# A change to a kernel

A Trainium2 kernel in raw Bass. Each change is traced through the code before it is run; then its result is given, and at the end why.

## The inputs

The reference program's inputs, by name, type and shape:

~~~text
x: float32 [32, 32, 512]
itok_B_0_23: int32 [32]
itok_B_0_2: int32 [32]
L0_cond_W: float32 [512, 512]
L0_cond_b: float32 [512]
L0_cond_lora_As: float32 [32, 512, 16]
L0_cond_lora_Bs: float32 [32, 16, 512]
L0_attn_Wq: float32 [512, 512]
L0_attn_Wk: float32 [512, 128]
L0_attn_Wv: float32 [512, 128]
L0_attn_Wo: float32 [512, 512]
L0_attn_cos: float32 [512, 16]
L0_attn_sin: float32 [512, 16]
L0_cond2_W: float32 [512, 512]
L0_cond2_lora_A: float32 [5, 512, 32]
L0_cond2_lora_B_w: float32 [512, 32]
L0_ffn_router_w: float32 [4, 512]
L0_ffn_A: float32 [4, 16, 512]
L0_ffn_B: float32 [4, 512, 16]
~~~

## The kernel

This version passes the check below. Parts that the changes do not touch are left out, as marked.

~~~python
from contextlib import ExitStack
import numpy as np
import concourse.bass as bass
from concourse import mybir
F32 = mybir.dt.float32
F32R = mybir.dt.float32r
I32 = mybir.dt.int32
ALU = mybir.AluOpType
ACT = mybir.ActivationFunctionType
AX = mybir.AxisListType
P = 128
B, T, D = 32, 32, 512
KT = D // P
G = 4
SEQ = B // G
TOK = SEQ * T
TT = TOK // P
HD, NG, PH = 16, 8, 4
R1, R2 = 16, 32
SLOTS, LABELS = 32, 5
E, R = 4, 16
EW = E * R + E
PAIRS = SEQ // 2
NEG = -3.0e38
STEPS = 9
POOL_SLOTS, ACT_SLOTS = 3, 1
C_ID, C_SEL, C_CAUSAL, C_KG, C_SLOT, C_LABEL, C_TRI, C_SIGN, C_N = 0, 128, 384, 416, 420, 428, 432, 464, 465
M_CS, M_BIAS, M_SMALL = 0, 2 * T, 2 * T + KT
M_N = M_SMALL + C_N - C_CAUSAL
W_RAT, W_BW, W_A2T, W_BT, W_N = 0, KT * EW, KT * EW + KT * P, KT * EW + KT * P + 2 * D, KT * EW + KT * P + 3 * D
def rope_rows():
    p = np.arange(P)
    return HD * (NG // 2 * (p // 64) + p % 32 // 8) + 8 * (p // 32 % 2) + p % 8
def shape_constants():
    c = np.zeros((P, C_N), np.float32)
# ... lines 36 to 44 left out
    for a in range(4):
        for half in range(2):
            for d in range(HD):
                c[HD * (a + 4 * half) + d, C_SEL + 64 * a + 32 * half + HD * (a % 2) + d] = 1
    return c
def program(nc, xt, xn, idt, wt, wq, wkv, wo, w2, mix_in, small_in, lA, lB, consts, out):
    ctx = ExitStack()
    with ctx:
        def sb(name, shape, dt=F32):
            return ctx.enter_context(nc.sbuf_tensor(name, shape, dt))
        def sem(name):
            return ctx.enter_context(nc.semaphore(name))
        K = sb("K", [P, C_CAUSAL])
# ... lines 58 to 61 left out
        WT = [sb(f"WT{i}", [P, KT, D], F32R) for i in "hl"]
        Wqn = sb("Wqn", [P, KT, D])
        Wq = [sb(f"Wq{i}", [P, KT, PH, P], F32R) for i in "hl"]
        Wkv = [sb(f"Wkv{i}", [P, KT, 2, P], F32R) for i in "hl"]
        Won = Wqn
        Wo = [sb(f"Wo{i}", [P, PH, D], F32R) for i in "hl"]
        BT = [sb("BTh", [P, D], F32R),
              sb("BTl", [P, D], F32R)]
        RL = sb("RL", [P, LABELS, KT, EW])
        RS = sb("RS", [P, SEQ, KT, EW])
        xF = [sb(f"xF{i}", [P, KT, TOK]) for i in range(3)]
        xT = [sb(f"xT{i}", [P, KT, TOK], F32R) for i in "hl"]
        A1 = [sb(f"A1{i}", [P, SEQ, R1, KT]) for i in range(2)]
        B1 = [sb(f"B1{i}", [P, D]) for i in range(2)]
        hT = sb("hT", [P, TOK])
        yS = [sb(f"yT{i}", [P, KT, TOK], F32R) for i in "hl"]
        qx = sb("qx", [P, PH, TOK])
        kx = sb("kx", [P, TOK])
        kv = sb("kv", [P, 2, TOK])
        qkc = sb("qkc", [P, PH + 1, TOK])
        qks = sb("qks", [P, PH + 1, TOK])
        sin2 = sb("sin2", [P, T])
        qr = sb("qr", [P, SEQ, PH, T])
        kr = sb("kr", [P, TOK])
        Kbd = sb("Kbd", [P, SEQ, NG // 2, T])
        Vbd = sb("Vbd", [P, SEQ, 2, 2 * HD])
# ... lines 88 to 93 left out
        PT = sb("PT", [P, 2, 4, P])
# ... lines 95 to 100 left out
        RAT = early[:, W_RAT:W_BW].rearrange("p (c n) -> p c n", c=KT)
# ... lines 102 to 116 left out
        mg = sb("mg", [P, TT, 2, E * R])
        mgT = sb("mgT", [P, TT, P], F32R)
        bank = [ctx.enter_context(nc.psum_tensor(f"bank{i}", [P, 512], F32)) for i in range(8)]
        FR, SMALL, SC, YB, ZB, XB = bank[0:2], bank[2], bank[3:5], bank[5], bank[6], bank[7]
        d_ids, d_K, d_mix, d_kv, d_o, d_w2, d_small, d_bt, d_xres, d_rs, d_slot_pool, d_slot_act, d_out_act, fin_act = map(
            sem, "d_ids d_K d_mix d_kv d_o d_w2 d_small d_bt d_xres d_rs d_slot_pool d_slot_act d_out_act fin_act".split())
        d_W = [sem(f"d_W{k}") for k in range(KT)]
        d_q = [sem(f"d_q{k}") for k in range(2)]
        d_x = [[sem(f"d_x{i}{h}") for h in range(2)] for i in range(3)]
        d_out = [sem(f"d_out{i}") for i in range(2)]
        d_slot = [sem(f"d_slot{i}") for i in range(2)]
        W2R_ps, W2R_sb, C4_ps, C4_sb, RL_ps, RL_sb, BT_h, zeroed, signed, blank = map(
            sem, "W2R_ps W2R_sb C4_ps C4_sb RL_ps RL_sb BT_h zeroed signed blank".split())
        WT_h, WT_l, Wq_h, Wq_l, Wkv_h, Wkv_l, Wo_h, Wo_l, BT_l, xT_h, xT_l, yT_h, yT_l, cT_l = map(
            sem, "WT_h WT_l Wq_h Wq_l Wkv_h Wkv_l Wo_h Wo_l BT_l xT_h xT_l yT_h yT_l cT_l".split())
        h_ps, h_sb, y_half, y_ps, q_ps, q_sb, kv_ps, kv_sb, kx_sb, k_sin, q_sin, k_cos, q_cos = map(
            sem, "h_ps h_sb y_half y_ps q_ps q_sb kv_ps kv_sb kx_sb k_sin q_sin k_cos q_cos".split())
        k_rope, q_rope, kbd_sb, vs_ps, vbd_sb = map(sem, "k_rope q_rope kbd_sb vs_ps vbd_sb".split())
        sc_ps, masked, maxed, shifted, exped, summed, recip, normed, pt_ps, pt_sb, ctx_ps, ctx_sb = map(
            sem, "sc_ps masked maxed shifted exped summed recip normed pt_ps pt_sb ctx_ps ctx_sb".split())
        wo_ps, x1_sb, x1T_ps, x1T_sb, mid_ps, mid_sb = map(
            sem, "wo_ps x1_sb x1T_ps x1T_sb mid_ps mid_sb".split())
        g_step, g_exp, g_mid, mgT_ps, mgT_h, mgT_l, dl_ps, fin_sb = map(
            sem, "g_step g_exp g_mid mgT_ps mgT_h mgT_l dl_ps fin_sb".split())
        ident = K[:, C_ID:C_ID + P]
        COS, SIN = mix[:, M_CS:M_CS + T], mix[:, M_CS + T:M_CS + 2 * T]
        bias = mix[:, M_BIAS:M_BIAS + KT]
        def small(col, n):
            return mix[:, M_SMALL + col - C_CAUSAL:M_SMALL + col - C_CAUSAL + n]
        def flat(ap):
            return ap.rearrange("p a b -> p (a b)")
        def load_slots(eng, g, seqs, arrived):
            for s in seqs:
                slot = eng.value_load(ids[0:1, 0, g * SEQ + s:g * SEQ + s + 1], min_val=0, max_val=SLOTS - 1)
                eng.dma_start(A1[g % 2][:, s].rearrange("p r k -> p (r k)"),
                              lA[bass.ds(slot, 1)].rearrange("a p n -> p (a n)")).then_inc(arrived, 16)
                eng.dma_start(B1[g % 2][R1 * s:R1 * (s + 1), :],
                              lB[bass.ds(slot, 1)].rearrange("a r o -> (a r) o")).then_inc(arrived, 16)
        block = ctx.enter_context(nc.Block())
        @block.sync
        def _(sp):
            xf = xn.rearrange("(g t s) u d -> g t (s u) d", g=G, t=TT)
            def load_x_half(g, h):
                sp.dma_start(xF[g % 3][:, 2 * h:2 * h + 2], xt[g, :, 2 * h:2 * h + 2]).then_inc(d_x[g % 3][h], 16)
            def load_x(g):
                if g >= 3:
                    sp.wait_ge(x1_sb, TT * (g - 2))
                for h in range(2):
                    load_x_half(g, h)
            def load_labels(g):
                if g:
                    sp.wait_ge(mid_ps, TT * g)
                else:
                    sp.wait_ge(RL_sb, KT)
                    sp.wait_ge(BT_l, 1)
                for s in range(SEQ):
                    label = sp.value_load(ids[0:1, 1, g * SEQ + s:g * SEQ + s + 1], min_val=0, max_val=LABELS - 1)
                    sp.dma_start(RS[:, s].rearrange("p k n -> p (k n)"),
                                 RL[:, bass.ds(label, 1)].rearrange("p a k n -> p (a k n)")).then_inc(d_rs, 16)
            def load_xres():
                for t in range(TT):
                    sp.dma_start(xres[:, t, :], xf[G - 1, t]).then_inc(d_xres, 16)
            def next_slots(g):
                if g >= 2:
                    sp.wait_ge(h_ps, g - 1)
                    sp.wait_ge(y_ps, 2 * (g - 1))
                load_slots(sp, g, range(SEQ), d_slot[g % 2])
            def load_w(k):
                sp.dma_start(Wn[:, k], wt[k]).then_inc(d_W[k], 16)
            def load_ids():
                sp.dma_start(ids[:], idt).then_inc(d_ids, 16)
            def load_wq(i):
                sp.dma_start(Wqn[:, 2 * i:2 * i + 2], wq[:, 2 * i:2 * i + 2]).then_inc(d_q[i], 16)
            def load_constants():
                sp.dma_start(K[:], consts[:, 0:C_CAUSAL]).then_inc(d_K, 16)
            def load_mix():
                sp.dma_start(mix[:], mix_in).then_inc(d_mix, 16)
            def first_slots():
                sp.wait_ge(d_ids, 16)
                load_slots(sp, 0, range(POOL_SLOTS + ACT_SLOTS, SEQ), d_slot[0])
            def load_wkv():
                sp.wait_ge(d_q[0], 16)
                sp.dma_start(Wkvn, wkv).then_inc(d_kv, 16)
            def load_w2():
                sp.wait_ge(WT_l, KT)
                sp.dma_start(W2[:], w2).then_inc(d_w2, 16)
            def load_small():
                sp.dma_start(early[:, 0:W_BT], small_in[:, 0:W_BT]).then_inc(d_small, 16)
            def load_wo():
                sp.wait_ge(Wq_l, KT)
                sp.dma_start(Won[:], wo).then_inc(d_o, 16)
            def load_b():
                sp.dma_start(Btn, small_in[:, W_BT:W_N]).then_inc(d_bt, 16)
            def store_tile(g, t):
                sp.wait_ge(fin_sb, TT * g + t + 1)
                if g == G - 1 and t == 1:
                    sp.dma_start(out[g, :, D + D // 2:2 * D], x1[:, 1, 1, D // 2:D]).then_inc(d_out[1], 16)
                    return
                sp.dma_start(out[g, :, D * t:D * (t + 1)], x1[:, g % 2, t, :]).then_inc(d_out[g % 2], 16)
            load_ids()
# ... lines 217 to 250 left out
        def _(act):
            def load_w(k):
                act.dma_start(Wn[:, k], wt[k]).then_inc(d_W[k], 16)
            def load_wq(i):
                act.dma_start(Wqn[:, 2 * i:2 * i + 2], wq[:, 2 * i:2 * i + 2]).then_inc(d_q[i], 16)
            def first_slot():
                act.wait_ge(d_ids, 16)
                load_slots(act, 0, range(POOL_SLOTS, POOL_SLOTS + ACT_SLOTS), d_slot_act)
            def copy(dst, src):
                return nc.scalar.copy(dst, src)
            def load_exp():
                act.wait_ge(zeroed, 1)
                nc.scalar.activation(gs[:], gr[:], ACT.Exp)
            def x_high(g, h):
                act.wait_ge(d_x[g % 3][h], 16 * (g // 3 + 1))
                if g:
                    act.wait_ge(y_ps, 2 * g)
                copy(flat(xT[0][:, 2 * h:2 * h + 2]), flat(xF[g % 3][:, 2 * h:2 * h + 2])).then_inc(xT_h, 1)
            def w_high(k):
                act.wait_ge(d_W[k], 16)
                copy(WT[0][:, k], Wn[:, k]).then_inc(WT_h, 1)
            def wq_high(c):
                act.wait_ge(d_q[c // 2], 16)
                copy(flat(Wq[0][:, c]), Wqn[:, c]).then_inc(Wq_h, 1)
            def wkv_high(i):
                act.wait_ge(d_kv, 16)
                copy(Wkv[0][:, 2 * i:2 * i + 2], Wkvn[:, 2 * i:2 * i + 2]).then_inc(Wkv_h, 1)
            def wo_high(h):
                act.wait_ge(d_o, 16)
                copy(Wo[0][:, h], Won[:, h]).then_inc(Wo_h, 1)
            def y_high(g, h):
                if g == 0:
                    act.wait_ge(d_mix, 16)
                act.wait_ge(y_ps, 2 * g + h + 1)
                for c in (2 * h, 2 * h + 1):
                    nc.scalar.activation(yS[0][:, c, :], FR[h][:, (c % 2) * TOK:(c % 2 + 1) * TOK], ACT.Identity,
                                         bias=bias[:, c:c + 1]).then_inc(yT_h, 1)
            def swap(dst, src):
                for r in range(0, P, 32):
                    i = copy(dst[r:r + 32], src[r ^ 32:(r ^ 32) + 32])
                return i
            def q_swap(g, h):
                act.wait_ge(q_ps, 2 * g + h + 1)
                swap(flat(qx[:, 2 * h:2 * h + 2]), FR[h][:]).then_inc(q_sb, 1)
            def kv_copy(g):
                act.wait_ge(kv_ps, g + 1)
                copy(flat(kv[:]), SMALL[:]).then_inc(kv_sb, 1)
            def k_swap(g):
                swap(kx[:], SMALL[:, 0:TOK]).then_inc(kx_sb, 1)
            def v_copy(g):
                act.wait_ge(vs_ps, g + 1)
                copy(Vbd[:].rearrange("p s h n -> p (s h n)"), SMALL[:]).then_inc(vbd_sb, 1)
            def w2r_copy():
                act.wait_ge(W2R_ps, 1)
                copy(flat(W2R), YB[:, 0:KT * EW]).then_inc(W2R_sb, 1)
            def b_high():
                act.wait_ge(d_bt, 16)
                nc.scalar.mul(BT[0][:], Btn, 4.0).then_inc(BT_h, 1)
            def exp(g, j):
                act.wait_ge(shifted, PAIRS * g + j + 1)
                nc.scalar.activation(flat(ex[:, j]), flat(sm[:, j % 2]), ACT.Exp, scale=HD ** -0.5).then_inc(exped, 1)
            def pt_copy(g, j, src):
                act.wait_ge(pt_ps, PAIRS * g + j + 1)
                copy(flat(PT[:, j % 2]), src[:]).then_inc(pt_sb, 1)
            def ctx_high(g, r, src):
                act.wait_ge(ctx_ps, 2 * g + r + 1)
                copy(cT[0][:, :, 4 * r:4 * r + 4, :].rearrange("p h s t -> p s h t"),
                     src[:].rearrange("p (s h t) -> p s h t", s=4, h=PH)).then_inc(ctx_sb, 1)
            def x1_cols(src):
                act.wait_ge(x1T_ps, 1)
                copy(flat(x1T[:, 0]), src[:]).then_inc(x1T_sb, 1)
            def last_cols(half, src):
                act.wait_ge(x1T_ps, TT + half)
                copy(flat(x1T[:, 1, 2 * half:2 * half + 2]), src[:, 0:D // 2]).then_inc(x1T_sb, 1)
            def last_finish(src):
                act.wait_ge(dl_ps, TT * G)
                copy(x1[:, 1, 1, 0:D // 2], src[:, 0:D // 2]).then_inc(fin_act, 1)
                act.wait_ge(fin_act, 1)
                act.dma_start(out[G - 1, :, D:D + D // 2], x1[:, 1, 1, 0:D // 2]).then_inc(d_out_act, 16)
            def gate_exp(g, ts, n=0):
                act.wait_ge(g_step, STEPS * (g + n) + 4)
                nc.scalar.activation(flat(le[:, ts]), flat(lm[:, ts]), ACT.Exp).then_inc(g_exp, 1)
            def mgT_copy(g, ts, src):
                act.wait_ge(mgT_ps, TT * g + ts.stop)
                copy(mgT[:, ts], src[:, 2 * P:4 * P].rearrange("p (t n) -> p t n", t=TT)[:, ts]).then_inc(mgT_h, ts.stop - ts.start)
# ... lines 336 to 429 left out
            exp(3, 1)
            pt_copy(3, 0, FR[0])
            exp(3, 2)
            pt_copy(3, 1, FR[1])
            exp(3, 3)
            ctx_high(3, 0, ZB)
            pt_copy(3, 2, FR[0])
            pt_copy(3, 3, FR[1])
            ctx_high(3, 1, SMALL)
            gate_exp(2, slice(0, TT))
            x1_cols(SC[0])
            mgT_copy(2, slice(0, TT), XB)
            last_cols(0, FR[0])
            last_cols(1, FR[1])
            gate_exp(3, slice(0, 1))
            gate_exp(3, slice(1, 2), 1)
            mgT_copy(3, slice(0, 1), SC[0])
            mgT_copy(3, slice(1, 2), SC[1])
            last_finish(SMALL)
        @block.gpsimd
        def _(pool):
            def norm(g, j):
                pool.wait_ge(recip, PAIRS * g + j + 1)
                nc.gpsimd.tensor_tensor(ex[:, j], ex[:, j],
                                        ri[:, j, :, None].broadcast_to((P, 2 * NG, T)), ALU.mult).then_inc(normed, 1)
            def shift(g, j):
                pool.wait_ge(maxed, PAIRS * g + j + 1)
                nc.gpsimd.tensor_tensor(sm[:, j % 2], sm[:, j % 2], mx[:, j, :, None].broadcast_to((P, 2 * NG, T)),
                                        ALU.subtract).then_inc(shifted, 1)
            def k_times_cos(g):
                if g == 0:
                    pool.wait_ge(d_mix, 16)
                pool.wait_ge(kv_sb, g + 1)
                nc.gpsimd.tensor_tensor(qkc[:, PH].rearrange("p (s t) -> p s t", t=T), kv[:, 0].rearrange("p (s t) -> p s t", t=T),
                                        COS[:, None, :].broadcast_to((P, SEQ, T)), ALU.mult).then_inc(k_cos, 1)
            def k_times_sin(g):
                if g == 0:
                    pool.wait_ge(signed, 1)
                pool.wait_ge(kx_sb, g + 1)
                nc.gpsimd.tensor_tensor(qks[:, PH].rearrange("p (s t) -> p s t", t=T), kx[:].rearrange("p (s t) -> p s t", t=T),
                                        sin2[:, None, :].broadcast_to((P, SEQ, T)), ALU.mult).then_inc(k_sin, 1)
            def k_sum(g):
                pool.wait_ge(k_sin, g + 1)
                pool.wait_ge(k_cos, g + 1)
                nc.gpsimd.tensor_tensor(kr[:], qkc[:, PH], qks[:, PH], ALU.add).then_inc(k_rope, 1)
            def q_sum(g, h):
                pool.wait_ge(q_sin, 2 * g + h + 1)
                pool.wait_ge(q_cos, 2 * g + h + 1)
                s = slice(2 * h, 2 * h + 2)
                nc.gpsimd.tensor_tensor(qr[:, :, s, :].rearrange("p s h t -> p h s t"),
                                        qkc[:, s].rearrange("p h (s t) -> p h s t", t=T),
                                        qks[:, s].rearrange("p h (s t) -> p h s t", t=T), ALU.add).then_inc(q_rope, 1)
            def k_blocks(g, r):
                pool.wait_ge(k_rope, g + 1)
                nc.gpsimd.tensor_tensor(Kbd[:, 4 * r:4 * r + 4],
                                        kr[:, 4 * T * r:4 * T * (r + 1)].rearrange("p (s t) -> p s t", t=T)[:, :, None].broadcast_to((P, 4, NG // 2, T)),
                                        small(C_KG, NG // 2)[:, None, :, None].broadcast_to((P, 4, NG // 2, T)), ALU.mult).then_inc(kbd_sb, 1)
            def first_slots():
                pool.wait_ge(d_ids, 16)
                load_slots(pool, 0, range(POOL_SLOTS), d_slot_pool)
# ... lines 490 to 551 left out
        def _(dve):
            V = nc.vector
            def x_low(g, h):
                dve.wait_ge(xT_h, 2 * g + h + 1)
                V.tensor_tensor(flat(xT[1][:, 2 * h:2 * h + 2]), flat(xF[g % 3][:, 2 * h:2 * h + 2]),
                                flat(xT[0][:, 2 * h:2 * h + 2].bitcast(F32)), ALU.subtract).then_inc(xT_l, 1)
            def w_low(k):
                dve.wait_ge(WT_h, k + 1)
                V.tensor_tensor(WT[1][:, k], Wn[:, k], WT[0][:, k].bitcast(F32), ALU.subtract).then_inc(WT_l, 1)
            def y_low(g, h):
                dve.wait_ge(yT_h, KT * g + 2 * h + 2)
                for c in (2 * h, 2 * h + 1):
                    V.scalar_tensor_tensor(out=yS[1][:, c], in0=FR[h][:, (c % 2) * TOK:(c % 2 + 1) * TOK], scalar=bias[:, c:c + 1],
                                           in1=yS[0][:, c].bitcast(F32), op0=ALU.add, op1=ALU.subtract).then_inc(yT_l, 1)
            def wq_low(c):
                dve.wait_ge(Wq_h, c + 1)
                V.tensor_tensor(flat(Wq[1][:, c]), Wqn[:, c], flat(Wq[0][:, c].bitcast(F32)), ALU.subtract).then_inc(Wq_l, 1)
            def wkv_low(i):
                dve.wait_ge(Wkv_h, i + 1)
                V.tensor_tensor(Wkv[1][:, 2 * i:2 * i + 2], Wkvn[:, 2 * i:2 * i + 2], Wkv[0][:, 2 * i:2 * i + 2].bitcast(F32),
                                ALU.subtract).then_inc(Wkv_l, 1)
            def wo_low(h):
                dve.wait_ge(Wo_h, h + 1)
                V.tensor_tensor(Wo[1][:, h], Won[:, h], Wo[0][:, h].bitcast(F32), ALU.subtract).then_inc(Wo_l, 1)
            def sine_sign():
                dve.wait_ge(d_mix, 16)
                V.tensor_tensor(sin2[:], SIN, small(C_SIGN, 1).broadcast_to((P, T)), ALU.mult).then_inc(signed, 1)
            def c4_blocks():
                dve.wait_ge(C4_ps, 1)
                V.tensor_tensor(C4, XB[:, None, 0:EW].broadcast_to((P, 4, EW)),
                                small(C_LABEL, 4)[:, :, None].broadcast_to((P, 4, EW)), ALU.mult).then_inc(C4_sb, 1)
            def label_sum(k, src):
                dve.wait_ge(W2R_sb, 1)
                dve.wait_ge(RL_ps, k + 1)
                V.tensor_tensor(RL[:, :, k], src[:, 0:LABELS * EW].rearrange("p (l n) -> p l n", l=LABELS),
                                W2R[:, k, None].broadcast_to((P, LABELS, EW)), ALU.add).then_inc(RL_sb, 1)
            def b_low():
                dve.wait_ge(BT_h, 1)
                V.scalar_tensor_tensor(out=BT[1][:], in0=Btn, scalar=4.0, in1=BT[0][:].bitcast(F32),
                                       op0=ALU.mult, op1=ALU.subtract).then_inc(BT_l, 1)
            def ctx_low(g, r, src):
                dve.wait_ge(ctx_sb, 2 * g + r + 1)
                V.tensor_tensor(cT[1][:, :, 4 * r:4 * r + 4, :].rearrange("p h s t -> p s h t"),
                                src[:].rearrange("p (s h t) -> p s h t", s=4, h=PH),
                                cT[0][:, :, 4 * r:4 * r + 4, :].bitcast(F32).rearrange("p h s t -> p s h t"),
                                ALU.subtract).then_inc(cT_l, 1)
            def adapter_mask(g):
                if g == 0:
                    dve.wait_ge(d_mix, 16)
                dve.wait_ge(h_ps, g + 1)
                V.tensor_tensor(hT[:].rearrange("p (q e t) -> p q e t", e=2, t=T),
                                SMALL[:, 0:2 * T].rearrange("p (e t) -> p e t", e=2)[:, None].broadcast_to((P, SEQ // 2, 2, T)),
                                small(C_SLOT, SEQ).rearrange("p (q e) -> p q e", e=2)[:, :, :, None].broadcast_to((P, SEQ // 2, 2, T)),
                                ALU.mult).then_inc(h_sb, 1)
            def mask(g, j):
                dve.wait_ge(sc_ps, PAIRS * g + j + 1)
                if g or j >= 2:
                    dve.wait_ge(exped, PAIRS * g + j - 1)
                V.tensor_tensor(sm[:, j % 2], SC[j % 2][:].rearrange("p (a s) -> p a s", s=T),
                                small(C_CAUSAL, T)[:, None].broadcast_to((P, 2 * NG, T)), ALU.add).then_inc(masked, 1)
            def top(g, j):
                dve.wait_ge(masked, PAIRS * g + j + 1)
                V.tensor_reduce(mx[:, j], sm[:, j % 2], AX.X, ALU.max).then_inc(maxed, 1)
            def sums(g, j):
                dve.wait_ge(exped, PAIRS * g + j + 1)
                V.tensor_reduce(su[:, j], ex[:, j], AX.X, ALU.add).then_inc(summed, 1)
                dve.wait_ge(summed, PAIRS * g + j + 1)
                V.reciprocal(ri[:, j], su[:, j]).then_inc(recip, 1)
            def q_cosine(g, h):
                s = slice(2 * h, 2 * h + 2)
                dve.wait_ge(q_sb, 2 * g + h + 1)
                if g:
                    dve.wait_ge(q_rope, 2 * g)
                V.tensor_tensor(qkc[:, s].rearrange("p h (s t) -> p (h s) t", t=T), FR[h][:].rearrange("p (a t) -> p a t", t=T),
                                COS[:, None, :].broadcast_to((P, 2 * SEQ, T)), ALU.mult).then_inc(q_cos, 1)
            def q_sine(g, h):
                s = slice(2 * h, 2 * h + 2)
                dve.wait_ge(q_sb, 2 * g + h + 1)
                if g:
                    dve.wait_ge(q_rope, 2 * g)
                else:
                    dve.wait_ge(signed, 1)
                V.tensor_tensor(qks[:, s].rearrange("p h (s t) -> p (h s) t", t=T), qx[:, s].rearrange("p h (s t) -> p (h s) t", t=T),
                                sin2[:, None, :].broadcast_to((P, 2 * SEQ, T)), ALU.mult).then_inc(q_sin, 1)
            def residual(g, t, src):
                dve.wait_ge(wo_ps, TT * g + t + 1)
                if g >= 2:
                    dve.wait_ge(d_out[g % 2], 16 * TT * (g // 2))
                if g < G - 1:
                    V.tensor_tensor(x1[:, g % 2, t], src[:], flat(xF[g % 3][:, 2 * t:2 * t + 2]), ALU.add).then_inc(x1_sb, 1)
                else:
                    dve.wait_ge(d_xres, 16 * TT)
                    V.tensor_tensor(x1[:, g % 2, t], src[:], xres[:, t], ALU.add).then_inc(x1_sb, 1)
            def last_residual(half, src):
                dve.wait_ge(wo_ps, TT * G + half)
                cols = slice(D // 2 * half, D // 2 * (half + 1))
                V.tensor_tensor(x1[:, 1, 1, cols], src[:, 0:D // 2], xres[:, 1, cols], ALU.add).then_inc(x1_sb, 1)
            def gate_step(ins):
                ins.then_inc(g_step, 1)
            def gate_rank(g, ts, src, n=0):
                nt = ts.stop - ts.start
                dve.wait_ge(mid_ps, TT * g + ts.stop)
                V.tensor_copy(mid[:, ts], src[:, 0:2 * P].rearrange("p (t n) -> p t n", t=TT)[:, ts, 0:EW]).then_inc(mid_sb, 1)
                dve.wait_ge(mid_sb, g + n + 1)
                lg = mid[:, ts, E * R:EW]
                of_j, of_e = lg[:, :, None, :].broadcast_to((P, nt, E, E)), lg[:, :, :, None].broadcast_to((P, nt, E, E))
                gate_step(V.tensor_reduce(m1[:, ts], lg, AX.X, ALU.max))
                gate_step(V.tensor_tensor(above[:, ts, :, 0], of_j, of_e, ALU.is_ge))
                gate_step(V.tensor_tensor(above[:, ts, :, 1], of_j, of_e, ALU.is_gt))
                dve.wait_ge(g_step, STEPS * (g + n) + 1)
                gate_step(V.tensor_tensor(lm[:, ts], lg, m1[:, ts, None].broadcast_to((P, nt, E)), ALU.subtract))
                dve.wait_ge(g_step, STEPS * (g + n) + 3)
# ... lines 664 to 667 left out
            def gate_weigh(g, ts, n=0):
                dve.wait_ge(g_step, STEPS * (g + n) + 6)
                dve.wait_ge(g_exp, g + n + 1)
                gate_step(V.scalar_tensor_tensor(out=gw[:, ts], in0=rk[:, ts], scalar=1.5, in1=le[:, ts],
                                                 op0=ALU.is_lt, op1=ALU.mult))
                dve.wait_ge(g_step, STEPS * (g + n) + 7)
                gate_step(V.tensor_reduce(gs[:, ts], gw[:, ts], AX.X, ALU.add))
                dve.wait_ge(g_step, STEPS * (g + n) + 8)
                gate_step(V.reciprocal(gr[:, ts], gs[:, ts]))
            def gate_rows(g, t, n=0):
                dve.wait_ge(g_step, STEPS * (g + n) + 9)
                for i in range(2):
                    V.scalar_tensor_tensor(out=mg[:, t, i].rearrange("p (e r) -> p e r", e=E),
                                           in0=mid[:, t, 0:E * R].rearrange("p (e r) -> p e r", e=E), scalar=gr[:, t:t + 1],
                                           in1=gw[:, t, :, None].broadcast_to((P, E, R)), op0=ALU.mult,
                                           op1=ALU.mult).then_inc(g_mid, 1)
            def mgT_low(g, ts, src):
                dve.wait_ge(mgT_h, TT * g + ts.stop)
                V.tensor_tensor(mgT[E * R:P, ts], src[E * R:P, 2 * P:4 * P].rearrange("p (t n) -> p t n", t=TT)[:, ts],
                                mgT[E * R:P, ts].bitcast(F32), ALU.subtract).then_inc(mgT_l, ts.stop - ts.start)
            def finish(g, t, src):
                dve.wait_ge(dl_ps, TT * g + t + 1)
                V.tensor_tensor(x1[:, g % 2, t], src[:], x1[:, g % 2, t], ALU.add).then_inc(fin_sb, 1)
            def last_finish(src):
                dve.wait_ge(dl_ps, TT * G + 1)
                V.tensor_copy(x1[:, 1, 1, D // 2:D], src[:, 0:D // 2]).then_inc(fin_sb, 1)
# ... lines 694 to 828 left out
            gate_rank(2, slice(0, TT), XB)
            residual(3, 0, SC[0])
            gate_weigh(2, slice(0, TT))
            last_residual(0, SC[1])
            gate_rows(2, 0)
            gate_rows(2, 1)
            last_residual(1, SMALL)
            mgT_low(2, slice(0, TT), XB)
            gate_rank(3, slice(0, 1), SC[0])
            gate_weigh(3, slice(0, 1))
            gate_rank(3, slice(1, 2), SC[1], 1)
            gate_rows(3, 0)
            gate_weigh(3, slice(1, 2), 1)
            finish(2, 0, XB)
            gate_rows(3, 1, 1)
            mgT_low(3, slice(0, 1), SC[0])
            finish(2, 1, YB)
            mgT_low(3, slice(1, 2), SC[1])
            finish(3, 0, SC[0])
            last_finish(FR[1])
        @block.tensor
        def _(pe):
            def mm(dst, lhsT, rhs, start, stop):
                return nc.tensor.matmul(dst, lhsT, rhs, start=start, stop=stop)
            def mm3(dst, lhsT, rhs, start, stop):
                mm(dst, lhsT[0], rhs[0], start, False)
                mm(dst, lhsT[0], rhs[1], False, False)
                return mm(dst, lhsT[1], rhs[0], False, stop)
            def keep_clock(n, dst):
                pe.wait_ge(blank, 1)
                for _ in range(n):
                    mm(dst[:, 0:P], still[:], still[:], True, True)
            def tr(dst, src, n=P):
                return nc.tensor.transpose(dst, src, ident[0:n, 0:n])
            def adapter_in(g):
                pe.wait_ge(d_slot[g % 2], 16 * 2 * (SEQ * (g // 2 + 1) - (0 if g % 2 else POOL_SLOTS + ACT_SLOTS)))
                if g == 0:
                    pe.wait_ge(d_slot_pool, 16 * 2 * POOL_SLOTS)
# ... lines 867 to 876 left out
                i.then_inc(h_ps, 1)
            def y_product(c, k, u, r, first=False):
                nc.tensor.matmul(FR[c // 2][:, (c % 2) * TOK:(c % 2 + 1) * TOK], WT[u][:, k, P * c:P * (c + 1)], xT[r][:, k],
                                 start=first, stop=False, skip_group_check=True)
            def y_first(k):
                pe.wait_ge(WT_h, k + 1)
                pe.wait_ge(xT_h, k // 2 + 1)
                for c in range(KT):
                    y_product(c, k, 0, 0, c % 2 == 0 and k == 0)
            def y_first_low(k):
                pe.wait_ge(xT_l, k // 2 + 1)
                for c in range(KT):
                    y_product(c, k, 0, 1)
                pe.wait_ge(WT_l, k + 1)
                for c in range(KT):
                    y_product(c, k, 1, 0)
            def y_base(g, c):
                pe.wait_ge(xT_l, 2 * (g + 1))
                pe.wait_ge(q_cos, 2 * (g - 1) + c // 2 + 1)
                for k in range(KT):
                    y_product(c, k, 0, 0, c % 2 == 0 and k == 0)
                    y_product(c, k, 0, 1)
                    y_product(c, k, 1, 0)
            def y_adapter(g, h):
                if h:
                    pe.wait_ge(y_half, g + 1)
                else:
                    pe.wait_ge(h_sb, g + 1)
                for n in range(2):
                    for e in ((1, 0) if h else (0, 1)):
                        rows, b = slice(P // 2 * e, P // 2 * (e + 1)), e ^ h
                        i = nc.tensor.matmul(FR[b][:, n * TOK + P * e:n * TOK + P * (e + 1)],
                                             B1[g % 2][rows, P * (2 * b + n):P * (2 * b + n + 1)], hT[rows, P * e:P * (e + 1)],
                                             start=False, stop=True, skip_group_check=True)
                        if h and n:
                            i.then_inc(y_ps, 1)
                if h == 0:
                    i.then_inc(y_half, 1)
            def q_tile(g, q):
                if g == 0:
                    pe.wait_ge(Wq_l, KT)
                pe.wait_ge(yT_l, KT * (g + 1))
                dst = FR[q // 2][:, (q % 2) * TOK:(q % 2 + 1) * TOK]
                for c in range(KT):
                    i = mm3(dst, [w[:, c, q] for w in Wq], [z[:, c] for z in yS], c == 0, c == KT - 1)
                if q % 2:
                    i.then_inc(q_ps, 1)
            def q_pair(g):
                if g == 0:
                    pe.wait_ge(Wq_l, KT)
                for half in range(2):
                    pe.wait_ge(yT_l, KT * g + 2 * (half + 1))
                    for q in range(2):
                        for c in (2 * half, 2 * half + 1):
                            for u, r in ((0, 0), (0, 1), (1, 0)):
                                i = nc.tensor.matmul(FR[0][:, q * TOK:(q + 1) * TOK], Wq[u][:, c, q], yS[r][:, c],
                                                     start=c == 0 and q == 0 and u == 0 and r == 0, stop=c == KT - 1 and u == 1,
                                                     skip_group_check=True)
                i.then_inc(q_ps, 1)
            def kv_tile(g, n):
                if g == 0:
                    pe.wait_ge(Wkv_l, 2)
                pe.wait_ge(yT_l, KT * (g + 1))
                for c in range(KT):
                    i = mm3(SMALL[:, TOK * n:TOK * (n + 1)], [w[:, c, n] for w in Wkv], [z[:, c] for z in yS], c == 0, c == KT - 1)
                if n:
                    i.then_inc(kv_ps, 1)
            def v_spread(g):
                if g == 0:
                    pe.wait_ge(d_K, 16)
                pe.wait_ge(kx_sb, g + 1)
                for s in range(SEQ):
                    for a in range(4):
                        i = mm(SMALL[T * a:T * (a + 1), 64 * s:64 * (s + 1)], kv[:, 1, T * s:T * (s + 1)],
                               K[:, C_SEL + 64 * a:C_SEL + 64 * (a + 1)], True, True)
                i.then_inc(vs_ps, 1)
            def fold_router(k):
                pe.wait_ge(d_small, 16)
                pe.wait_ge(d_w2, 16)
                for c in range(KT):
                    i = mm(YB[:, EW * k:EW * (k + 1)], W2[:, c, P * k:P * (k + 1)], RAT[:, c], c == 0, c == KT - 1)
                if k == KT - 1:
                    i.then_inc(W2R_ps, 1)
            def fold_label_b():
                for c in range(KT):
                    i = mm(XB[:, 0:EW], Bw4[:, c], RAT[:, c], c == 0, c == KT - 1)
                i.then_inc(C4_ps, 1)
            def fold_labels(k, dst):
                pe.wait_ge(C4_sb, 1)
                if k == 1:
                    pe.wait_ge(W2R_sb, 1)
                if k == 3:
                    pe.wait_ge(RL_sb, 1)
                mm(dst[:, 0:4 * EW], A2T[:, 0, k], C4.rearrange("p l n -> p (l n)"), True, True)
                mm(dst[:, 4 * EW:LABELS * EW], A2T[:, 1, k], C4[:, 3], True, True).then_inc(RL_ps, 1)
            def scores(g, r):
                pe.wait_ge(q_rope, 2 * g + 2)
                if g or r:
                    pe.wait_ge(masked, PAIRS * g + 2 * r)
                pe.wait_ge(kbd_sb, 2 * g + r + 1)
                for s in range(4):
                    for i in range(2):
                        rows = slice(P // 2 * i, P // 2 * (i + 1))
                        m = mm(SC[i][:, P * s:P * (s + 1)], qr[rows, 4 * r + s].rearrange("p h t -> p (h t)"),
                               Kbd[rows, 4 * r + s].rearrange("p g t -> p (g t)"), True, True)
                        if s == 3:
                            m.then_inc(sc_ps, 1)
            def p_transposes(g, j, dst):
                if g == 0 and j < 2:
                    pe.wait_ge(RL_sb, KT)
                if 0 < g < G - 1 and j >= 2:
                    pe.wait_ge(fin_sb, TT * g)
                pe.wait_ge(normed, PAIRS * g + j + 1)
                for s in range(4):
                    i = tr(dst[:, P * s:P * (s + 1)], flat(ex[:, j])[:, P * s:P * (s + 1)])
                i.then_inc(pt_ps, 1)
            def context(g, r, dst):
                pe.wait_ge(pt_sb, PAIRS * g + 2 * (r + 1))
                pe.wait_ge(vbd_sb, g + 1)
                if r:
                    pe.wait_ge(cT_l, 2 * g + 1)
                for s in range(4):
                    for q in range(NG // 2):
                        half, rows = q // 2, slice(2 * T * (q % 2), 2 * T * (q % 2 + 1))
                        i = mm(dst[2 * HD * q:2 * HD * (q + 1), P * s:P * (s + 1)], Vbd[rows, 4 * r + s, half],
                               PT[rows, half, s], True, True)
                i.then_inc(ctx_ps, 1)
            def project(g, o, dst):
                pe.wait_ge(cT_l, 2 * g + 2)
                if g == 0:
                    pe.wait_ge(Wo_l, PH)
                for h in range(PH):
                    i = mm3(dst[:, TOK * (o % 2):TOK * (o % 2 + 1)], [w[:, h, P * o:P * (o + 1)] for w in Wo],
                            [c[:, h].rearrange("p s t -> p (s t)") for c in cT], h == 0, h == PH - 1)
                if o % 2:
                    i.then_inc(wo_ps, 1)
            def project_rows(half, dst):
                pe.wait_ge(cT_l, 2 * G - 1)
                for h in (2 * half, 2 * half + 1):
                    i = mm3(dst[:], [c[:, h, 0:SEQ // 2].rearrange("p s t -> p (s t)") for c in cT],
                            [w[:, h] for w in Wo], h == 0, h == PH - 1)
                if half:
                    i.then_inc(wo_ps, 1)
            def project_cols(half, dst):
                pe.wait_ge(cT_l, 2 * G)
                cols = slice(D // 2 * half, D // 2 * (half + 1))
                for h in range(PH):
                    i = mm3(dst[:, 0:D // 2], [c[:, h, SEQ // 2:SEQ].rearrange("p s t -> p (s t)") for c in cT],
                            [w[:, h, cols] for w in Wo], h == 0, h == PH - 1)
                i.then_inc(wo_ps, 1)
            def last_transposes(half, dst):
                pe.wait_ge(x1_sb, TT * G + half)
                for k in range(2):
                    i = tr(dst[:, P * k:P * (k + 1)], x1[:, 1, 1, P * (2 * half + k):P * (2 * half + k + 1)])
                i.then_inc(x1T_ps, 1)
            def x1_transposes(dst):
                pe.wait_ge(x1_sb, TT * (G - 1) + 1)
                for k in range(KT):
                    i = tr(dst[:, P * k:P * (k + 1)], x1[:, 1, 0, P * k:P * (k + 1)])
                i.then_inc(x1T_ps, 1)
            def mid_logits(g, t, dst):
                if g < G - 1:
                    pe.wait_ge(x1_sb, TT * (g + 1))
                else:
                    pe.wait_ge(x1T_sb, 1 + 2 * t)
                pe.wait_ge(d_rs, 16 * SEQ * (g + 1))
                for k in range(KT):
                    for s in range(4):
                        cols = xG[g % 2][:, k, P * t + T * s:P * t + T * (s + 1)] if g < G - 1 else x1T[:, t, k, T * s:T * (s + 1)]
                        i = mm(dst[T * s:T * (s + 1), P * t:P * t + EW], cols, RS[:, 4 * t + s, k], k == 0, k == KT - 1)
                i.then_inc(mid_ps, 1)
            def mid_transpose(g, t, dst):
                pe.wait_ge(g_mid, 2 * (TT * g + t + 1))
                tr(dst[:, P * (TT + t):P * (TT + t + 1)], flat(mg[:, t])).then_inc(mgT_ps, 1)
            def delta(g, half, dst):
                pe.wait_ge(mgT_l, TT * (g + 1))
                if g == 0:
                    pe.wait_ge(BT_l, 1)
                for k in range(2):
                    for u in range(2):
                        i = mm(dst[:, TOK * k:TOK * (k + 1)], BT[u][:, P * (2 * half + k):P * (2 * half + k + 1)],
                               flat(mgT[:]), u == 0, u == 1)
                i.then_inc(dl_ps, 1)
            def carry(half, dst):
                pe.wait_ge(x1_sb, TT * G + 1)
                if half:
                    pe.wait_ge(x1T_sb, 3)
                mm(dst[:, 0:D // 2], ident, x1[:, 1, 1, D // 2 * half:D // 2 * (half + 1)], True, False)
            def last_delta(half, dst):
                pe.wait_ge(mgT_l, TT * G)
                for u in range(2):
                    i = mm(dst[:, 0:D // 2], mgT[:, 1], BT[u][:, D // 2 * half:D // 2 * (half + 1)], False, u == 1)
                i.then_inc(dl_ps, 1)
            def delta_rows(t, dst):
                pe.wait_ge(mgT_l, TT * (G - 1) + t + 1)
                mm(dst[:], mgT[:, t], BT[0][:], True, False)
                mm(dst[:], mgT[:, t], BT[1][:], False, True).then_inc(dl_ps, 1)
            keep_clock(10, ZB)
            y_first(0)
            y_first(1)
            keep_clock(4, ZB)
            y_first_low(0)
            y_first(2)
            y_first_low(1)
            y_first(3)
            y_first_low(2)
            adapter_in(0)
            y_first_low(3)
            y_adapter(0, 0)
            y_adapter(0, 1)
            keep_clock(6, ZB)
            q_pair(0)
            q_tile(0, 2)
            q_tile(0, 3)
            kv_tile(0, 0)
            kv_tile(0, 1)
            y_base(1, 0)
            fold_router(0)
            fold_label_b()
            fold_router(1)
            fold_router(2)
            fold_router(3)
            fold_labels(0, ZB)
            fold_labels(1, YB)
            fold_labels(2, XB)
            fold_labels(3, ZB)
            v_spread(0)
            scores(0, 0)
            adapter_in(1)
            y_base(1, 2)
            y_base(1, 1)
            y_base(1, 3)
            y_adapter(1, 0)
            y_adapter(1, 1)
            scores(0, 1)
            p_transposes(0, 0, ZB)
            q_pair(1)
            q_tile(1, 2)
            q_tile(1, 3)
            kv_tile(1, 0)
            p_transposes(0, 1, YB)
            kv_tile(1, 1)
            y_base(2, 0)
            y_base(2, 1)
            context(0, 0, ZB)
            p_transposes(0, 2, YB)
            p_transposes(0, 3, XB)
            v_spread(1)
            context(0, 1, ZB)
            y_base(2, 2)
# ... lines 1127 to 1141 left out
            p_transposes(1, 1, YB)
            q_pair(2)
            q_tile(2, 2)
            q_tile(2, 3)
# ... lines 1146 to 1171 left out
            kv_tile(3, 1)
            q_pair(3)
            q_tile(3, 2)
            p_transposes(2, 1, YB)
# ... lines 1176 to 1190 left out
            project(2, 3, YB)
            p_transposes(3, 0, FR[0])
            p_transposes(3, 1, FR[1])
            mid_logits(2, 0, XB)
            mid_logits(2, 1, XB)
            context(3, 0, ZB)
            p_transposes(3, 2, FR[0])
            p_transposes(3, 3, FR[1])
            project_rows(0, SC[0])
            context(3, 1, SMALL)
            project_rows(1, SC[0])
            project_cols(0, SC[1])
            project_cols(1, SMALL)
            x1_transposes(SC[0])
            mid_transpose(2, 0, XB)
            last_transposes(0, FR[0])
            mid_transpose(2, 1, XB)
            mid_logits(3, 0, SC[0])
            last_transposes(1, FR[1])
            delta(2, 0, XB)
            mid_logits(3, 1, SC[1])
            keep_clock(6, ZB)
            delta(2, 1, YB)
            mid_transpose(3, 0, SC[0])
            carry(1, FR[1])
            carry(0, SMALL)
            mid_transpose(3, 1, SC[1])
            delta_rows(0, SC[0])
            last_delta(0, SMALL)
            last_delta(1, FR[1])
def kernel(**inputs):
    import concourse.bacc as bacc
    from concourse.bass_utils import run_bass_kernel_spmd
    a = {k: np.asarray(v) for k, v in inputs.items()}
    def tiles(w):
        return w.reshape(KT, P, -1).transpose(1, 0, 2)
    x = a["x"]
    bw, a2, fB = a["L0_cond2_lora_B_w"], a["L0_cond2_lora_A"], a["L0_ffn_B"]
    rat = tiles(np.concatenate([a["L0_ffn_A"].reshape(E * R, D), a["L0_ffn_router_w"]], 0).T).reshape(P, -1)
    bw4 = np.tile(tiles(bw), (1, 1, 4)).reshape(P, -1)
    a2t = np.concatenate([a2[i:i + 4].transpose(0, 2, 1).reshape(4 * R2, D) for i in range(2)], 1)
    bt = np.tile(fB.transpose(0, 2, 1).reshape(E * R, D), (2, 1))
    rows = rope_rows()
    cs = [a[n][0:T].T[rows % HD] for n in ("L0_attn_cos", "L0_attn_sin")]
    laid = [
        ("xt", x.reshape(G, TOK, KT, P).transpose(0, 3, 2, 1)),
        ("xn", x),
        ("idt", np.stack([a["itok_B_0_23"], a["itok_B_0_2"]])[None]),
# ... lines 1239 to 1242 left out
        ("w2", tiles(a["L0_cond2_W"])),
        ("mix", np.concatenate([*cs, a["L0_cond_b"].reshape(KT, P).T, shape_constants()[:, C_CAUSAL:]], 1)),
        ("small", np.concatenate([rat, bw4, a2t, bt], 1)),
        ("la", a["L0_cond_lora_As"].reshape(SLOTS, KT, P, R1).transpose(0, 2, 3, 1).reshape(SLOTS, P, R1 * KT)),
        ("lb", a["L0_cond_lora_Bs"]),
        ("constants", shape_constants()),
    ]
    nc = bacc.Bacc("TRN2", target_bir_lowering=False, num_devices=1)
    arrays, args = {}, []
    for name, v in laid:
        arrays[name] = np.ascontiguousarray(v)
        args.append(nc.dram_tensor(name, arrays[name].shape, mybir.dt.from_np(arrays[name].dtype), kind="ExternalInput").ap())
    args.append(nc.dram_tensor("out", (G, P, KT * TOK), F32, kind="ExternalOutput").ap())
    program(nc, *args)
    r = run_bass_kernel_spmd(nc, [arrays], core_ids=[0])
    o = r.results[0]["out"]
    cols = o[0:G - 1].reshape(G - 1, P, KT, TOK).transpose(0, 3, 2, 1).reshape(-1, T, D)
    rows = o[G - 1].reshape(P, TT, D).transpose(1, 0, 2).reshape(-1, T, D)
    return np.concatenate([cols, rows], 0)
~~~

## The check

Each version is built for the chip and then run in the instruction-level simulator with its race detector on. The run must end, and the outputs must be finite and agree with the reference within bounds. A version can fail by a data race, a semaphore race, a deadlock, NaN or inf, wrong values, a read of memory that it has not written, or a refusal by the build. The simulator fills memory that was never written with NaN and refuses most reads of bytes that still belong to an earlier tile.

## Change 1, to the kernel above

~~~diff
--- before.py
+++ after.py
@@ -922,16 +922,24 @@
                 if q % 2:
                     i.then_inc(q_ps, 1)
             def q_pair(g):
-                if g == 0:
-                    pe.wait_ge(Wq_l, KT)
+                def product(c, q, u, r, start=False):
+                    return nc.tensor.matmul(FR[0][:, q * TOK:(q + 1) * TOK], Wq[u][:, c, q], yS[r][:, c],
+                                            start=start, stop=c == KT - 1 and r == 1, skip_group_check=True)
                 for half in range(2):
+                    cs = (2 * half, 2 * half + 1)
+                    pe.wait_ge(yT_h, KT * g + 2 * (half + 1))
+                    for q in range(2):
+                        for c in cs:
+                            product(c, q, 0, 0, c == 0 and q == 0)
+                    if g == 0:
+                        pe.wait_ge(Wq_l, 2 * (half + 1))
+                    for q in range(2):
+                        for c in cs:
+                            product(c, q, 1, 0)
                     pe.wait_ge(yT_l, KT * g + 2 * (half + 1))
                     for q in range(2):
-                        for c in (2 * half, 2 * half + 1):
-                            for u, r in ((0, 0), (0, 1), (1, 0)):
-                                i = nc.tensor.matmul(FR[0][:, q * TOK:(q + 1) * TOK], Wq[u][:, c, q], yS[r][:, c],
-                                                     start=c == 0 and q == 0 and u == 0 and r == 0, stop=c == KT - 1 and u == 1,
-                                                     skip_group_check=True)
+                        for c in cs:
+                            i = product(c, q, 0, 1)
                 i.then_inc(q_ps, 1)
             def kv_tile(g, n):
                 if g == 0:
~~~

### Trace

1. The diff has one hunk, inside `q_pair(g)` on the tensor queue.
   - The opening `pe.wait_ge(Wq_l, KT)` for g == 0 goes. In its place `pe.wait_ge(Wq_l, 2 * (half + 1))` stands after the high×high products of each half.
   - A helper `product(c, q, u, r, start)` writes bank `FR[0]`, columns `q * TOK:(q + 1) * TOK`, from `Wq[u][:, c, q]` and `yS[r][:, c]`.
   - A new `pe.wait_ge(yT_h, KT * g + 2 * (half + 1))` stands before the (0,0) products. The old `yT_l` wait moves down to just before the (u=0, r=1) products.
   - `stop` now goes with r == 1 instead of u == 1, and `i` is bound only in the last loop.

2. Shapes and sums. TOK = 8 * 32 = 256, so q = 0 fills columns 0:256 of `FR[0]` and q = 1 fills 256:512, one 2 KiB bank of 512 fp32. Each half issues 4 products three times, 12 in all. Two halves make 24, as before: (0,0), (0,1) and (1,0) for c = 0..3 and q = 0, 1. The sum is therefore the same apart from its order. Only the first product, c = 0 and q = 0, has start set. The Trainium skill's PSUM page says that such a flag clears the written bits of the whole bank on the quadrants written. The first q = 1 product thus finds clear bits and overwrites, and all others add. The helper reads the same operands as the old body, so legality is unchanged. `stop` falls on c = 3, r = 1, in the last group of products. The final `i` is product(3, 1, 0, 1), the last matmul, so `q_ps` still goes up once per call.

3. The semaphore counts. `y_high(g, h)` increments `yT_h` once per c, two per half, four per g. For g = 0 the thresholds are 2 and 4; for g = 2 they are 10 and 12; for g = 3 they are 14 and 16. All are reachable. `wq_low(c)` gives `Wq_l` one increment per c, so 2 covers c = 0, 1 and 4 covers c = 2, 3, provided the unseen call order on the vector queue is ascending. `wq_low(c)` itself waits `Wq_h` at c + 1, which fits ascending order. Could a new wait close a cycle? `y_high` needs only `y_ps` (and `d_mix` at g = 0), and `y_ps` comes from `y_adapter`, earlier on the tensor queue. The `yT_h` wait is also weaker than the `yT_l` wait that follows it, since `y_low` waits on `yT_h`. No printed line makes a cycle.

4. Who else touches `FR[0]` at that time? `y_high(g, 0)` reads it:
   `nc.scalar.activation(yS[0][:, c, :], FR[h][:, (c % 2) * TOK:(c % 2 + 1) * TOK], ...)`.
   Its two reads are finished once `yT_h` reaches KT * g + 2. `y_low(g, 0)` also reads the bank:
   `V.scalar_tensor_tensor(out=yS[1][:, c], in0=FR[h][:, (c % 2) * TOK:(c % 2 + 1) * TOK], ...)`.
   Its two increments are on `yT_l`. The question is whether the new first write to `FR[0]` is held until those two vector reads end.

5. First trip, g = 0, half = 0. The vector queue passes `dve.wait_ge(yT_h, KT * g + 2 * h + 2)`, that is `yT_h >= 2`, and then reads `FR[0]` columns 0:256 for c = 0 and 256:512 for c = 1. The tensor queue passes `pe.wait_ge(yT_h, KT * g + 2 * (half + 1))`, also `yT_h >= 2`, and starts product(0, 0, 0, 0, True), which overwrites `FR[0]` columns 0:256 with a q product. Both engines are released by the same value. In the old code `pe.wait_ge(yT_l, KT * g + 2)` stood before every write of the bank; now it stands after eight of the half's products.

6. Is there another order for g = 0? Just before `q_pair(0)` the tensor queue runs `y_adapter(0, 1)` and `keep_clock(6, ZB)`. `y_adapter` produces the y sum that `y_low` reads, so none of its waits can imply that `y_low(0, 0)` is done. `keep_clock` waits `blank` at 1, and the very first call, `keep_clock(10, ZB)`, already met that before any y product. It orders nothing here. The next candidate, `pe.wait_ge(Wq_l, 2)`, comes after the four (0,0) products. Whatever the hidden vector order gives, it cannot protect those four. No wait lies between the `FR[0]` reads of `y_low(0, 0)` and the first overwrite.

7. What the overlap does. The PSUM page of the Trainium skill states that a tensor write and a vector read of one bank × quadrant at once raise a collision, and that colliding reads return wrong data. Even without an exact overlap, a late `y_low` would subtract `yS[0]` from q products instead of from y, spoiling the low part. The access is unordered on every schedule, whatever the timing, so the race detector has a pair to report: the matmul write and the vector read of `FR[0]`.

8. Second half, g = 0: the tensor queue waits `yT_h >= 4`. `y_low(0, 1)` reads `FR[1]`, while `q_pair` writes only `FR[0]`, and `yT_l >= 2` was met at the end of half 0. That half adds no conflict on the bank. `yS[0]` for c = 2, 3 is covered by `yT_h`, and `yS[1]` by the moved `yT_l` wait.

9. `Wq[0]` at g = 0. The old `Wq_l >= KT` implied every `Wq_h` copy was finished. The first (0,0) products now read `Wq[0][:, 0, 0]` and its neighbours with no wait on `Wq_h` or `Wq_l`. `wq_high(c)` and `y_high` are both on the scalar queue, whose call order is left out. Whether the `yT_h` wait stands in for `Wq_h` depends on those lines and is not guessed. At worst it is a second unordered pair.

10. Other trips. `q_pair(1)` follows `p_transposes(0, 0, ZB)`, whose `normed >= 1` concerns g = 0 softmax. `q_pair(2)` follows `p_transposes(1, 1, YB)`, which waits `normed` at 6. Whether these happen to order `y_low` rests on vector lines not printed. `q_pair(3)` follows `kv_tile(3, 1)`, which waits `yT_l >= 16`, so that trip is closed. One open trip is enough, and g = 0 is open.

11. Weighing. The `FR[0]` write released by the same `yT_h >= 2` that releases `y_low(0, 0)` is certain from printed lines and comes early. The possible `Wq[0]` gap would be the same kind of fault, or a read of unwritten bytes, but it hangs on hidden order. Wrong values could follow only as a consequence. The forecast is a data race on PSUM bank `FR[0]` between the tensor and vector engines.

Verdict before the run: it fails with a data race (chance of passing: 3 in 100).

### Result

The version failed with a data race.

~~~text
PsumBankConflict: PSUM bank conflict (core 0): PE WRITE(bank0) and the earlier DVE READ(bank0) both use PSUM bank 0, partitions 0-31, and nothing orders them: the earlier instruction is DVE instruction #15 and engine PE is only synchronized with DVE instructions through #11.
Prior Instruction I-1534 : DVE TensorScalarPtr out=[dt.float32r@yTl_set+256:[[1024, 128], [1, 256]]] in=[dt.float32@bank0_set+256:[[512, 128], [1, 256]], dt.float32@mixed_set+65:[[149, 128], [1, 1]], dt.float32@yTh_set+256:[[1024, 128], [1, 256]]] op0=AluOpType.add reverse0=False op1=AluOpType.subtract reverse1=False apply_transpose=False is_tensor_scalar_addr=False is_scalar_tensor_tensor=True is_tensor_tensor_scan=False negate_second_output=False  update:S[yT_l]++1
Current Instruction I-2096 :  PE Matmult wait:S[yT_h]>=2 out=[dt.float32@bank0_set:[[512, 128], [1, 256]]] in=[dt.float32r@yTh_set:[[1024, 128], [1, 256]], dt.float32r@Wqh_set:[[2048, 128], [1, 128]]] start_tensor_calc=True stop_tensor_calc=False tile_size=(128, 128) tile_position=(0, 0) 
~~~

## Trying a fix

Steps 5 and 6 found this fault. Bias column `mixed_set+65` marks the c = 1 read of `y_low(0, 0)`, DVE #15; PE knows DVE only through #11. The write carries `yT_h`>=2. The repair needs `yT_l` before the first `FR[0]` write, and `Wq_h` for step 9's possible gap.

~~~diff
--- before.py
+++ after.py
@@ -926,6 +926,9 @@
                     return nc.tensor.matmul(FR[0][:, q * TOK:(q + 1) * TOK], Wq[u][:, c, q], yS[r][:, c],
                                             start=start, stop=c == KT - 1 and r == 1, skip_group_check=True)
+                pe.wait_ge(yT_l, KT * g + 2)
                 for half in range(2):
                     cs = (2 * half, 2 * half + 1)
+                    if g == 0:
+                        pe.wait_ge(Wq_h, 2 * (half + 1))
                     pe.wait_ge(yT_h, KT * g + 2 * (half + 1))
                     for q in range(2):
~~~

Both `y_low(g, 0)` reads end before any write of `FR[0]`. In half 1 the high products still start on `yT_h`, while `y_low(g, 1)` reads only `FR[1]`, and the split `Wq_l` waits stay. `Wq_h` at 2 and 4 covers the weights read, given ascending copies. All counts were already needed by the old waits, so no new deadlock is expected. The left-out queue order is the remaining risk. Chance of passing: 93 in 100.

The patched version passed the check.

The run confirms that a `yT_l` wait before the first `FR[0]` write orders the bank; it was not run on a chip. That wait cures the fault. It gives up half 0's start ahead of `yT_l`, while half 1 keeps its own. Trip 3 had neither to lose, since `kv_tile(3, 1)` already waits `yT_l` at 16. At g = 0, half 0 still names only `Wq_l` at 2; whether its `yT_l` wait implies all of `Wq_l` rests on left-out lines. No run tested the `Wq_h` waits alone, so whether they are needed rests on left-out lines. At g = 0, another free bank could keep the early start, if `q_swap` and `q_cosine` read it too and its next writer waits for them.

## Why change 1 failed

The deciding rule is in the message and in the Trainium skill's PSUM page: two engines may not use one bank × quadrant at the same time, and disjoint columns give no cover. Before the change the `yT_l` wait stood ahead of every q product of its half, so the vector reads of the y sum ended first.

On a chip, an actual overlap would raise `PSUM_COLLISION` and spoil the read by that page, and a late `y_low` would read q products (not run).

The trace in hindsight. Step 5 decided it: both engines are released by `yT_h >= 2`, and the write precedes the `yT_l` wait. Step 6 showed that nothing else on the tensor queue orders the pair.

Step 9 left `Wq[0]` open, on the scalar queue's left-out order. The patched version adds `Wq_h` waits at 2 and 4, so its pass does not show whether the gap was real. Step 10's trips 1 and 2 rested on left-out lines; the patched version waits on `yT_l` in every trip, so no run tests them open. The ascending order of `wq_low` in step 3 was assumed, and that of `wq_high` is assumed by the `Wq_h` counts.

To carry over. When a matmul that reuses a PSUM bank is moved ahead of a wait, list every other engine that may still read or write that bank on the quadrants the matmul writes. Check that the remaining waits, directly or through a chain, come after the last such access, not only after the producer of the matmul's operands.
